# A change to a kernel

A Trainium2 kernel in raw Bass. Each change is traced through the code before it is run; then its result is given, and at the end why.

## The inputs

From the reference program:

~~~python
kernel_name = 'mk_adaln_attn_ffn_d2_seqx_r4_9a46e1'
~~~

The reference program's inputs, by name, type and shape:

~~~text
x: float32 [8, 512, 256]
cond_512: float32 [8, 128]
itok_BxS_0_999: int32 [8, 512]
itok_BxS_0_4: int32 [8, 512]
cond_64: float32 [8, 64]
fside_Bx32_0: float32 [8, 32]
mask_BxS_ik0: int32 [8, 512]
L0_cond_k_aff_w: float32 [256, 128]
L0_cond_k_aff_b: float32 [256]
L0_cond_k_w: float32 [256, 256]
L0_cond_k_b: float32 [256]
L0_cond_o_aff_w: float32 [256, 128]
L0_cond_o_aff_b: float32 [256]
L0_cond_o_w: float32 [256, 256]
L0_cond_o_b: float32 [256]
L0_attn_w_qkv: float32 [768, 256]
L0_attn_b_qkv: float32 [768]
L0_attn_w1_write: float32 [64, 256]
L0_attn_w2_write: float32 [64, 256]
L0_attn_w1_read: float32 [64, 256]
L0_attn_w2_read: float32 [64, 256]
L0_attn_w_out: float32 [256, 256]
L0_attn_b_out: float32 [256]
L0_attn_decay_logits: float32 [16]
L0_attn_bias_scale: float32 [16]
L0_cond2_pw_g: float32 [250, 256]
L0_cond2_pw_b: float32 [250, 256]
L0_cond2_cp_g: float32 [5, 256]
L0_cond2_cp_b: float32 [5, 256]
L0_cond2_tm_g: float32 [5, 256]
L0_cond2_tm_b: float32 [5, 256]
L0_cond2_ms_g: float32 [3, 256]
L0_cond2_ms_b: float32 [3, 256]
L0_cond2_mem_W1: float32 [128, 256]
L0_cond2_mem_b1: float32 [256]
L0_cond2_mem_W2: float32 [256, 256]
L0_cond2_mem_b2: float32 [256]
L0_cond2_mem_g: float32 [256]
L0_cond2_mem_be: float32 [256]
L0_cond2_noi_W1: float32 [64, 256]
L0_cond2_noi_b1: float32 [256]
L0_cond2_noi_W2: float32 [256, 256]
L0_cond2_noi_b2: float32 [256]
L0_cond2_noi_g: float32 [256]
L0_cond2_noi_be: float32 [256]
L0_cond2_res_W1: float32 [32, 256]
L0_cond2_res_b1: float32 [256]
L0_cond2_res_W2: float32 [256, 256]
L0_cond2_res_b2: float32 [256]
L0_cond2_res_g: float32 [256]
L0_cond2_res_be: float32 [256]
L0_cond2_int_W1: float32 [1536, 256]
L0_cond2_int_b1: float32 [256]
L0_cond2_int_W2: float32 [256, 256]
L0_cond2_int_b2: float32 [256]
L0_cond2_int_g: float32 [256]
L0_cond2_int_be: float32 [256]
L0_cond2_aw: float32 [6]
L0_ffn_Wr: float32 [256, 8]
L0_ffn_br: float32 [8]
L0_ffn_W1: float32 [8, 256, 1024]
L0_ffn_b1: float32 [8, 1024]
L0_ffn_W2: float32 [8, 1024, 256]
L0_ffn_b2: float32 [8, 256]
L1_cond_down_project: float32 [256, 64]
L1_cond_down_gamma: float32 [128, 64]
L1_cond_down_beta: float32 [128, 64]
L1_cond_up_project: float32 [64, 256]
L1_cond_up_gamma: float32 [128, 256]
L1_cond_up_beta: float32 [128, 256]
L1_attn_Wq: float32 [256, 256]
L1_attn_bq: float32 [256]
L1_attn_Wk: float32 [256, 256]
L1_attn_bk: float32 [256]
L1_attn_Wv: float32 [256, 256]
L1_attn_bv: float32 [256]
L1_attn_Wo: float32 [256, 256]
L1_attn_bo: float32 [256]
L1_attn_orf: float32 [64, 16]
L1_cond2_W_dec: float32 [128, 7710]
L1_cond2_b_dec: float32 [7710]
L1_cond2_V: float32 [30, 256]
L1_ffn_weight_q: int8 [256, 256]
L1_ffn_weight_scale: float32 [256]
L1_ffn_bias: float32 [256]
~~~

## The kernel

This version passes the check below. Parts that the changes do not touch are left out, as marked.

~~~python
from contextlib import ExitStack
import numpy as np
import concourse.bass as bass
from concourse import mybir
F32 = mybir.dt.float32
BF16 = mybir.dt.bfloat16
I32 = mybir.dt.int32
I8 = mybir.dt.int8
U32 = mybir.dt.uint32
ALU = mybir.AluOpType
ACT = mybir.ActivationFunctionType
X = mybir.AxisListType.X
P = 128
B, S, D = 8, 512, 256
T = S // P
K2 = D // P
H, DH = 16, 16
HG = 4
E, CAP, HID = 8, 80, 1024
SLOTS = E * CAP
# ... lines 21 to 27 left out
NOFF = 6
# ... lines 29 to 36 left out
    out, at = {}, 0
# ... lines 38 to 41 left out
def spread(ap, at, n, step=0):
    dims = [list(d) for d in ap.ap]
    dims.insert(at, [step, n])
    return bass.AP(ap.tensor, ap.offset, dims)
def program(nc, a, out, scratch_kind="Internal", parts="ABC"):
    R0, n0 = offsets(ROWS0)
    R1, n1 = offsets(ROWS1)
    x1_d = nc.dram_tensor("x1_d", [B, P, T, D], F32, kind=scratch_kind).ap()
# ... lines 50 to 57 left out
    with top:
        def sb_in(ctx, name, shape, dt=F32):
            return ctx.enter_context(nc.sbuf_tensor(name, shape, dt))
        bank = [top.enter_context(nc.psum_tensor(f"bank{i}", [P, 512], F32)) for i in range(8)]
        ident = sb_in(top, "ident", [P, P])
# ... lines 63 to 76 left out
            def done(ins):
                n[0] += 1
                ins.then_inc(sem, 1)
                return n[0]
            def settle():
                eng.wait_ge(sem, n[0])
            return done, settle
        if True:
            l0 = ExitStack()
            with l0:
# ... lines 87 to 92 left out
                wint2 = sb("wint2", [P, K2, D])
# ... lines 94 to 108 stand in the diff
                with st:
# ... lines 110 to 118 left out
                    cst = sbt("cst", [P, 8])
# ... lines 120 to 149 left out
                    with sctx:
                        s = Sems(sctx, "s0")
                        with nc.Block() as block:
                            @block.sync
                            def _(sp):
                                for dst, name in ((cond, "cond"), (affw, "affw"), (affb, "affb"), (kow, "kow"),
                                                  (dlr, "dlr"), (cst, "cst"), (ident, "ident")):
                                    sp.dma_start(dst[:], a[name]).then_inc(s("load1"), 16)
                                sp.dma_start(rows[:], spread(a["rows0"], 0, P)).then_inc(s("load1"), 16)
                                for dst, name in ((posd, "posd"), (low, "low"), (w1all, "w1all"), (m1, "m1"), (m2, "m2"),
                                                  (ib1, "ib1"), (wqk, "wqk")):
                                    sp.dma_start(dst[:], a[name]).then_inc(s("load2"), 16)
                                sp.dma_start(mrow[:], spread(a["mrow"], 0, B)).then_inc(s("load2"), 16)
# ... lines 163 to 169 stand in the diff
                                sp.wait_ge(s("drow_ok"), 1)
# ... lines 171 to 177 left out
                                    sp.dma_start(wdec_d[n // K2, :, n % K2, :], wde[:, n % 2, :]).then_inc(s(f"wstored{n % 2}"), 16)
                                sp.wait_ge(s("stored"), 48)
                                sp.wait_ge(s("wstored0"), 8 * B * K2)
                                sp.wait_ge(s("wstored1"), 8 * B * K2)
                                sp.wait_ge(s("load4"), 160)
                                sp.wait_ge(s("load1"), 128)
                                sp.wait_ge(s("load2"), 128)
                                sp.wait_ge(s("load3"), 80)
                            @block.gpsimd
                            def _(pool):
                                pool.memset(ones[:], 1.0).then_inc(s("ones_ok"), 1)
# ... lines 189 to 191 left out
                            def _(pe):
# ... lines 193 to 296 left out
                            def _(dve):
# ... lines 298 to 341 left out
                                done(dve.tensor_tensor(wdiag[:], wdiag[:], spread(low[:], 1, H), ALU.mult))
# ... lines 343 to 348 stand in the diff
                                last.then_inc(s("g1_pre"), 1)
# ... lines 350 to 358 left out
                                for j in range(3):
                                    last = dve.bn_aggr(mmv[:, j, 0:2], mstat[:, j, :])
                                last.then_inc(s("mvar"), 1)
# ... lines 362 to 395 left out
                x1 = sb("x1", [P, T, D])
# ... lines 397 to 399 left out
                kx = sb("kx", [P, T, 2 * D])
# ... lines 401 to 409 left out
                rs = sb("rs", [P, T, H])
# ... lines 411 to 432 stand in the diff
                rsum = sb("rsum", [P, T, H])
                rinv = sb("rinv", [P, T, H])
# ... lines 435 to 441 left out
                aT3 = gbf[:, 0:K2 * S].rearrange("p (m s) -> p m s", m=K2)
# ... lines 443 to 457 stand in the diff
                    with lctx:
# ... lines 459 to 471 left out
                        with nc.Block() as block:
                            @block.sync
                            def _(sp):
                                if b1 is not None:
                                    sp.dma_start(xT, a["xT"][b1].rearrange("p m s -> p m s")).then_inc(s("x_in"), 16)
                                    sp.dma_start(demk[:], spread(prow_d[b1, 0:D], 0, P)).then_inc(s("x_in"), 16)
# ... lines 478 to 487 stand in the diff
                                        sp.wait_ge(s("bf_ok"), 2 * m + 2)
                                        sp.dma_start(buf_d[:, :, m, b3, :].rearrange("e p c -> p e c"),
# ... lines 490 to 492 left out
                                if b3 is not None:
                                    sp.wait_ge(s("x1_out"), 16)
                                    sp.wait_ge(s("out3"), 48)
                            @block.gpsimd
                            def _(pool):
                                def gather(src, dst, k):
                                    for t in range(T):
                                        if k:
                                            pool.wait_ge(s(f"gath{t}"), 16 * k)
                                        pool.indirect_dma_start(
                                            out=dst[:, t, :], out_offset=None, in_=src,
                                            in_offset=bass.IndirectOffsetOnAxis(ap=ids[:, k * T + t:k * T + t + 1].bitcast(U32), axis=0))\
# ... lines 505 to 510 stand in the diff
                                    gather(a["pw"], gac, 0)
# ... lines 512 to 520 stand in the diff
                                    pool.wait_ge(s("z_ok"), T)
                                    tt, ss = gb[:, :, 2 * D:3 * D], gac[:, :, 0:D]
                                    pool.tensor_tensor(tt, nA[:], tt, ALU.mult).then_inc(s("pool_own"), 1)
# ... lines 524 to 529 left out
                                    pool.tensor_tensor(ss, nA[:], ss, ALU.mult).then_inc(s("pool_own"), 1)
                                    pool.wait_ge(s("pool_own"), 2)
# ... lines 532 to 537 stand in the diff
                                    pool.wait_ge(s("sc_wide"), 1)
                                    for d in range(1, 8):
                                        last = pool.tensor_copy(sc[:, :, H - d, 0:H], sc[:, :, d, H - d:2 * H - d])
                                    last.then_inc(s("sc_full"), 1)
# ... lines 542 to 551 left out
                            def _(pe):
# ... lines 553 to 579 left out
                                def router_stream():
# ... lines 581 to 625 left out
# ... lines 626 to 632 stand in the diff
# ... lines 633 to 642 left out
                                def project():
                                    pe.wait_ge(s("c0_ok"), 1)
                                    for t in range(T):
                                        if t >= 2:
                                            pe.wait_ge(s("qk_ev"), t - 1)
                                            pe.wait_ge(s("vl_ok"), t - 1)
# ... lines 649 to 655 stand in the diff
                                        mm.then_inc(s("vl_mm"), 1)
                                        for m in range(K2):
                                            mm = pe.matmul(bq[:], now(m), wqk[:, m, :], start=(m == 0), stop=(m == K2 - 1))
                                        mm.then_inc(s("qk_mm"), 1)
                                def turn_features():
                                    pe.wait_ge(s("qk_ok"), 1)
                                    pe.wait_ge(s("pad_ok"), 1)
                                    for g in range(HG):
                                        for side in range(2):
# ... lines 665 to 667 left out
                                            for t in range(T):
                                                src = qk[:, t, side, HG * g:HG * g + HG, :].rearrange("p h r -> p (h r)")
                                                mm = pe.transpose(bank[n % 4][:, t * P:(t + 1) * P], src, ident[:])
                                            mm.then_inc(s("qkT_mm"), 1)
# ... lines 672 to 702 stand in the diff
# ... lines 703 to 707 left out
                                def values(u):
# ... lines 709 to 726 stand in the diff
                                    project()
# ... lines 728 to 751 stand in the diff
                            def _(act):
                                done, settle = chain_of(act, s("act_own"))
                                def token_stream():
                                    yield AT["kx"]
                                    act.wait_ge(s("kx_half"), 1)
                                    act.copy(kx[:, :, D:2 * D], kx[:, :, 0:D]).then_inc(s("kx_dup"), 1)
                                    yield AT["full"] + 2
                                    act.wait_ge(s("ex_in"), 1)
                                    act.activation(ex[:], ex[:], ACT.Exp, scale=0.25).then_inc(s("ex_ok"), 1)
                                    yield AT["turn1"] + 1
                                    for m in range(K2):
                                        act.wait_ge(s("aT_mm"), m + 1)
                                        act.copy(aT1[:, m, :], bank[SIDE[m]][:]).then_inc(s("aT_ok"), 1)
# ... lines 765 to 772 left out
                                def router_stream():
# ... lines 774 to 805 left out
                                    act.activation(pe8[:, 0], pe8[:, 0], ACT.Exp).then_inc(s("re_ok"), 1)
                                    w = SLOTS // 2
                                    for n in range(4):
                                        yield AT["disp"] + 3 * (n // 2) + n % 2 + 1
                                        act.wait_ge(s("bf_mm"), n + 1)
                                        act.copy(bfT[:, n // 2, (n % 2) * w:(n % 2 + 1) * w], bank[SIDE[n % 2]][:, 0:w]).then_inc(s("bf_ok"), 1)
                                def exps(u):
# ... lines 813 to 817 left out
                                    act.activation(pr[:, u % 3, 0:n], bank[u % 2][:, 0:n], ACT.Exp, bias=nmax[:, u % 4:u % 4 + 1],
                                                   accum_out=rsum[:, i, h:h + 1]).then_inc(s("exp_ok"), 1)
                                def turned(u):
                                    n = (units[u][1] + 1) * P
                                    act.wait_ge(s("turn_mm"), u + 1)
# ... lines 823 to 838 stand in the diff
                                        act.wait_ge(s("qkT_mm"), 2 * g + 1)
# ... lines 840 to 859 stand in the diff
# ... lines 860 to 943 left out
                                def router_stream():
# ... lines 945 to 980 left out
                                    dve.tensor_tensor(q(0), q(0), spread(sm[:, 0], 2, E), ALU.subtract).then_inc(s("re_in"), 1)
# ... lines 982 to 987 left out
                                    for k in range(2):
# ... lines 989 to 994 left out
                                        step(dve.tensor_reduce(ix, q(4), X, ALU.min))
                                        step(dve.tensor_tensor(oh, io, spread(ix, 2, E), ALU.is_equal))
# ... lines 997 to 1003 stand in the diff
                                    for k in range(2):
                                        yield AT["pos"] + 1 + k
                                        at, keep, slot = sm[:, 6 + k], sm[:, 8 + k], sm[:, 10 + k]
# ... lines 1007 to 1021 left out
                                        else:
                                            last.then_inc(s("gi_ok"), 1)
# ... lines 1024 to 1028 left out
                                def features():
                                    for t in range(T):
                                        dve.wait_ge(s("qk_mm"), t + 1)
                                        dve.tensor_tensor(qk[:, t, :, :, 0:DH].rearrange("p s h d -> p (s h) d"),
                                                          bank[2 * (t % 2)][:].rearrange("p (s d) -> p s d", d=DH),
                                                          row("bqk").rearrange("p (s d) -> p s d", d=DH), ALU.add)\
                                            .then_inc(s("qk_ev"), 1)
# ... lines 1036 to 1043 stand in the diff
                                    settle()
# ... lines 1045 to 1048 left out
                                    dve.tensor_reduce(ln[:], lb, X, ALU.add).then_inc(s("len2"), 1)
# ... lines 1050 to 1060 left out
                                    for n in range(4):
                                        line, at = n // 2, DH + NOFF * (n % 2)
                                        src = la[:, :, H * line:H * line + H, :]
                                        if line:
                                            src = src[:, :, :, ::-1]
                                        last = dve.tensor_tensor(qk[:, :, line, :, at:at + NOFF], src, spread(lf[:, n], 3, NOFF), ALU.mult)
                                    last.then_inc(s("qk_ok"), 1)
                                    advance(side, AT["h1"])
                                    for g in (1, 3):
                                        dve.wait_ge(s("qkT_mm"), 2 * g + 1)
# ... lines 1071 to 1115 stand in the diff
                                    token_weights()
                                if b2 is not None:
# ... lines 1118 to 1131 stand in the diff
                if "A" in parts:
# ... lines 1133 to 1214 left out
def layer1(nc, a, out, bank, ident, sb_in, Sems, chain_of, x1_d, gate_d, y_d, prow_d, wdec_d, PR, R1, n1):
    NP = H // 2
# ... lines 1217 to 1219 left out
        sb = lambda name, shape, dt=F32: sb_in(l1, name, shape, dt)
# ... lines 1221 to 1231 left out
        identb = sb("identb1", [P, P], BF16)
        row = lambda f: rows[:, R1[f][0]:R1[f][1]]
# ... lines 1234 to 1527 left out
                                dve.tensor_tensor(v["on"][:, t, :].rearrange("p (h d) -> p h d", d=DH), o[:, :, 0:DH],
                                                  spread(v["den"][:, t, :], 2, DH), ALU.mult).then_inc(s("on_ok"), 1)
# ... lines 1530 to 1560 left out
def layouts(i):
# ... lines 1562 to 1579 left out
    o["obcol"] = i["L0_cond_o_b"].reshape(K2, P).T
    wqkv = i["L0_attn_w_qkv"].T
# ... lines 1582 to 1588 stand in the diff
# ... lines 1589 to 1596 left out
    o["ident"] = np.eye(P, dtype=f)
    o["identb"] = np.eye(P, dtype=mybir.dt.np(BF16))
# ... lines 1599 to 1605 stand in the diff
# ... lines 1606 to 1657 left out
~~~

## The check

Each version is built for the chip and then run in the instruction-level simulator with its race detector on. The run must end, and the outputs must be finite and agree with the reference within bounds. A version can fail by a data race, a semaphore race, a deadlock, NaN or inf, wrong values, a read of memory that it has not written, or a refusal by the build. The simulator fills memory that was never written with NaN and refuses most reads of bytes that still belong to an earlier tile.

## Change 1, to the kernel above

~~~diff
--- before.py
+++ after.py
@@ -94,15 +94,16 @@
                 wr = sb("wr", [P, K2, E])
                 rows = sb("rows", [P, n0])
                 obcol = sb("obcol", [P, K2])
-                tri = sb("tri", [P, P])
-                ones = sb("ones", [P, P])
+                tri = sb("tri", [P, P], BF16)
+                ones = sb("ones", [P, P], BF16)
                 negb = sb("negb", [P, P], BF16)
                 identb = sb("identb", [P, P], BF16)
                 iota = sb("iota", [P, SLOTS])
                 wdiag = sb("wdiag", [P, H, P])
                 facr = sb("facr", [P, H])
                 facw = sb("facw", [P, H])
-                fack = sb("fack", [P, HG, 4])
+                fack = sb("fack", [P, HG, 5])
+                sel = sb("sel", [H // 2, P])
                 sign = sb("sign", [P, 2 * H, NOFF])
                 row = lambda f: rows[:, R0[f][0]:R0[f][1]]
                 st = ExitStack()
@@ -163,7 +164,7 @@
                                 for dst, name in ((dgu, "dgu"), (wdc, "wdc"), (bdc, "bdc"), (bdl, "bdl"), (vv, "vv")):
                                     sp.dma_start(dst[:], a[name]).then_inc(s("load3"), 16)
                                 for dst, name in ((wvl, "wvl"), (wout, "wout"), (wint2, "wint2"), (wr, "wr"),
-                                                  (obcol, "obcol"), (tri, "tri"), (negb, "negb"), (identb, "identb")):
+                                                  (obcol, "obcol"), (sel, "sel"), (tri, "tri"), (negb, "negb"), (identb, "identb")):
                                     sp.dma_start(dst[:], a[name]).then_inc(s("load4"), 16)
                                 sp.dma_start(iota[:], spread(a["iota"], 0, P)).then_inc(s("load4"), 16)
                                 sp.dma_start(sign[:], spread(a["sign"], 0, P)).then_inc(s("load4"), 16)
@@ -343,6 +344,7 @@
                                 done(dve.tensor_tensor(facr[:], facr[:], row("bs"), ALU.mult))
                                 done(dve.tensor_scalar(fack[:, :, 0:3], fack[:, :, 0:3], cst[:, 3:4], cst[:, 2:3], ALU.mult, ALU.add))
                                 done(dve.tensor_copy(fack[:, :, 3], spread(cst[:, 4:5], 1, HG)[:, :, 0]))
+                                done(dve.tensor_copy(fack[:, :, 4], spread(cst[:, 2:3], 1, HG)[:, :, 0]))
                                 dve.wait_ge(s("m1_mm"), 3)
                                 for j in range(3):
                                     last = dve.tensor_tensor(g1[:, j, :], bank[3 + j][0:B, 0:D], mrow[:, j, 0, :], ALU.add)
@@ -411,22 +413,25 @@
                 wo = sb("wo", [P, K2, D])
                 demk = sb("demk", [P, D])
                 pc1 = sb("pc1", [P, 8])
-                xN = sb("xN", [P, T, D])
-                vls = sb("vls", [P, T, 2 * D])
+                pts = kx[:].rearrange("p t f -> p (t f)")[:, 0:T * D].rearrange("p (t f) -> p t f", t=T)
+                vp = sb("vp", [P, T, H // 2, 3 * DH])
+                v_of = lambda t, c: vp[:, t, :, 2 * DH * c:2 * DH * c + DH]
                 att_buf = sb("att_buf", [P, T * 2 * H * 32])
                 qk = att_buf[:].rearrange("p (t s h r) -> p t s h r", t=T, s=2, h=H)
                 pr = att_buf[:, 0:3 * S].rearrange("p (n s) -> p n s", n=3)
                 prT = att_buf[:, 3 * S:6 * S].rearrange("p (n s) -> p n s", n=3)
-                dbias = att_buf[:, 6 * S:8 * S].rearrange("p (n i k) -> p n i k", n=2, k=P)
+                dbias = att_buf[:, 6 * S:6 * S + 2 * P].rearrange("p (n k) -> p n k", k=P)
+                rT = att_buf[0:H // 2, 6 * S + 2 * P:7 * S + 2 * P]
                 qT = sb("qT", [P, HG, S])
-                k0T = sb("k0T", [P, HG, S])
-                k1T = sb("k1T", [P, HG, 2 * P])
-                k2T = sb("k2T", [P, HG, P])
-                kiT = sb("kiT", [P, HG, S])
+                NKB = 4 * (T - 1) + T + 1
+                kk = sb("kk", [P, HG, NKB * P])
+                def blocks(g, at, n):
+                    ap = kk[:, g, at * P:(at + 1) * P]
+                    return ap if n == 1 else bass.AP(ap.tensor, ap.offset, [list(ap.ap[0]), [(T + 1) * P, n], list(ap.ap[-1])])
+                tiles_of = lambda src, n: src[:, 0:P] if n == 1 else src[:, 0:n * P].rearrange("p (n k) -> p n k", k=P)
+                KEYS = ((0, 4, 4), (1, 4, 3), (4, 3, 0), (8, 2, 1), (12, 1, 2))
                 lines = qT[:].rearrange("p g s -> p (g s)")[:, 0:2 * T * 2 * H * NOFF].rearrange("p (n t s c) -> p n t s c", n=2, t=T, c=NOFF)
                 la, lb = lines[:, 0], lines[:, 1]
-                aT2 = k0T[:, 0:K2, :]
-                nA2 = sb("nA2", [P, T, D])
                 ln = sb("ln", [P, T, 2 * H])
                 lf = sb("lf", [P, 4, T, H])
                 nmax = sb("nmax", [P, 4])
@@ -443,15 +448,19 @@
                 hT = gbf[:, K2 * S:2 * K2 * S].rearrange("p (m s) -> p m s", m=K2)
                 cat = sb("cat", [P, 8, S])
                 disp = cat[:].rearrange("p n s -> p (n s)")[:, 0:T * SLOTS].rearrange("p (t c) -> p t c", t=T)
+                aT2 = cat[:].rearrange("p n s -> p (n s)")[:, T * SLOTS:T * SLOTS + K2 * S].rearrange("p (m s) -> p m s", m=K2)
                 nA = sb("nA", [P, T, D])
+                xN = nA
                 nB = sb("nB", [P, T, D])
                 stat = sb("stat", [P, T, 6])
                 mv = sb("mv", [P, T, 4])
                 pe8 = sb("pe8", [P, 8, T, E])
+                picks = sb("picks", [P, T, E], BF16)
                 sm = sb("sm", [P, 16, T])
                 gi = sb("gi", [P, 4, T])
-                units = [(h, i) for h in range(H) for i in (3, 0, 2, 1)]
+                units = [(2 * p + c, i) for p in range(H // 2) for i in (3, 0, 2, 1) for c in range(2)]
                 N = len(units)
+                long_before = [sum(i == T - 1 for _, i in units[0:u]) for u in range(N)]
                 SIDE = (6, 7)
                 def iteration(b1, b2, b3):
                     lctx = ExitStack()
@@ -478,10 +487,12 @@
                                 if b3 is not None:
                                     sp.dma_start(ids[:], a["ids"][b3]).then_inc(s("ids_in"), 16)
                                     sp.dma_start(boff[:], spread(a["boff"][b3, :], 0, P)).then_inc(s("ids_in"), 16)
+                                if b3 is not None:
+                                    sp.dma_start(x1_d[b3], x1[:]).then_inc(s("x1_out"), 16)
+                                    sp.wait_ge(s("ss_ok"), 1)
                                 if b2 is not None:
                                     sp.dma_start(xN[:], a["xN"][b2]).then_inc(s("xn_in"), 16)
                                 if b3 is not None:
-                                    sp.dma_start(x1_d[b3], x1[:]).then_inc(s("x1_out"), 16)
                                     sp.wait_ge(s("gi_ok"), 1)
                                     sp.dma_start(gate_d[b3], gi[:].rearrange("p k t -> p (k t)")).then_inc(s("out3"), 16)
                                     for m in range(K2):
@@ -505,6 +516,9 @@
                                             .then_inc(s(f"gath{t}"), 16)
                                 if b2 is not None:
                                     pool.memset(cT[:, :, 0:1], 0.0).then_inc(s("c0_ok"), 1)
+                                    for t in range(T):
+                                        last = pool.memset(vp[:, t, :, DH:2 * DH], 0.0)
+                                    last.then_inc(s("gap_ok"), 1)
                                     pool.memset(qk[:, :, :, :, 28:32], 0.0).then_inc(s("pad_ok"), 1)
                                 if b3 is not None:
                                     pool.wait_ge(s("ids_in"), 32)
@@ -512,9 +526,10 @@
                                     gather(a["cptm"], gb, 1)
                                 if b2 is not None:
                                     pool.wait_ge(s("vl_ok"), T)
-                                    pool.tensor_tensor(vls[:, :, 0:D], vls[:, :, 0:D], spread(row("bv"), 1, T), ALU.add).then_inc(s("v_ok"), 1)
-                                    pool.wait_ge(s("xn_in"), 16)
-                                    pool.tensor_tensor(xN[:], xN[:], spread(row("bout"), 1, T), ALU.add).then_inc(s("xb_ok"), 1)
+                                    for t in range(T):
+                                        for c in range(2):
+                                            last = pool.tensor_tensor(v_of(t, c), v_of(t, c), row("bv").rearrange("p (n c d) -> p n c d", c=2, d=DH)[:, :, c], ALU.add)
+                                    last.then_inc(s("v_ok"), 1)
                                 if b3 is not None:
                                     for t in range(T):
                                         pool.wait_ge(s(f"gath{t}"), 32)
@@ -532,6 +547,9 @@
                                     pool.tensor_tensor(ss, ss, gac[:, :, D:2 * D], ALU.add).then_inc(s("ss_ok"), 1)
                                     for t in range(T):
                                         pool.dma_reset(range(s(f"gath{t}").num, s(f"gath{t}").num + 1))
+                                if b2 is not None:
+                                    pool.wait_ge(s("xn_in"), 16)
+                                    pool.tensor_tensor(xN[:], xN[:], spread(row("bout"), 1, T), ALU.add).then_inc(s("xb_ok"), 1)
                                 if b1 is not None:
                                     pool.wait_ge(s("sc_low"), 2 * T)
                                     pool.tensor_copy(sc[:, :, 1:8, H:2 * H], sc[:, :, 1:8, 0:H]).then_inc(s("sc_wide"), 1)
@@ -626,7 +644,7 @@
                                     pe.wait_ge(s("pick_ok"), 1)
                                     for t in range(T):
                                         for j in range(t + 1):
-                                            mm = pe.matmul(bank[SIDE[1]][:, t * E:(t + 1) * E], (tri if j == t else ones)[:], pe8[:, 5, j, :],
+                                            mm = pe.matmul(bank[SIDE[1]][:, t * E:(t + 1) * E], (tri if j == t else ones)[:], picks[:, j, :],
                                                            start=(j == 0), stop=(j == t))
                                     mm.then_inc(s("pos_mm"), 1)
                                     w = SLOTS // 2
@@ -649,7 +667,7 @@
                                         bq, bl = bank[2 * (t % 2)], bank[2 * (t % 2) + 1]
                                         now = lambda m: cT[:, m, 1 + t * P:1 + (t + 1) * P]
                                         before = lambda m: cT[:, m, t * P:(t + 1) * P]
-                                        for lo, hi, at in ((0, 320, now), (320, 384, before), (384, 512, now)):
+                                        for lo, hi, at in ((0, 448, now), (448, 512, before)):
                                             for m in range(K2):
                                                 mm = pe.matmul(bl[:, lo:hi], at(m), wvl[:, m, lo:hi],
                                                                start=(m == 0), stop=(m == K2 - 1))
@@ -672,31 +690,24 @@
                                     pe.wait_ge(s("qkT_ok0"), 4)
                                     pe.wait_ge(s("qkT_ok1"), 4)
                                     pe.wait_ge(s("v_ok"), 1)
-                                def incidence(h):
-                                    g, r = h // HG, 32 * (h % HG)
-                                    if h:
-                                        pe.wait_ge(s("dbias_ok"), h)
-                                    for j in range(T):
-                                        mm = pe.matmul(bank[2][:, j * P:(j + 1) * P], qT[r:r + 32, g, j * P:(j + 1) * P],
-                                                       kiT[r:r + 32, g, j * P:(j + 1) * P], start=True, stop=True)
-                                    mm.then_inc(s("inc_mm"), 1)
+                                    pe.wait_ge(s("gap_ok"), 1)
                                 def score(u):
                                     h, i = units[u]
                                     g, r = h // HG, 32 * (h % HG)
+                                    q = qT[r:r + 32, g, i * P:(i + 1) * P]
+                                    if i == T - 1:
+                                        if long_before[u]:
+                                            pe.wait_ge(s("inc_used"), long_before[u])
+                                        if u == N // 2:
+                                            pe.wait_ge(s("att_ok"), 1)
+                                        pe.matmul(bank[2][:, 0:P], q, kk[r:r + 32, g, (NKB - 1) * P:NKB * P], start=True, stop=True)
                                     if u >= 2:
                                         pe.wait_ge(s("exp_ok"), u - 1)
                                     lg = bank[u % 2]
-                                    q = lambda n: qT[r:r + n, g, i * P:(i + 1) * P]
-                                    for j in range(i):
-                                        kk = (k0T, k1T, k2T)[i - 1 - j]
-                                        pe.matmul(lg[:, j * P:(j + 1) * P], q(32), kk[r:r + 32, g, j * P:(j + 1) * P],
-                                                  start=True, stop=True)
-                                    pe.matmul(lg[:, i * P:(i + 1) * P], q(DH), k0T[r:r + DH, g, i * P:(i + 1) * P],
-                                              start=True, stop=False)
+                                    n = min(i + 2, T) * P
+                                    pe.matmul(lg[:, 0:n], q, kk[r:r + 32, g, T * i * P:T * i * P + n], start=True, stop=True)
                                     pe.matmul(lg[:, i * P:(i + 1) * P], identb[:], negb[:], start=False, stop=True)\
                                         .then_inc(s("score_mm"), 1)
-                                    if u % T == T - 1 and h + 1 < H:
-                                        incidence(h + 1)
                                 def turn(u):
                                     h, i = units[u]
                                     pe.wait_ge(s("exp_ok"), u + 1)
@@ -709,18 +720,32 @@
                                     h, i = units[u]
                                     pe.wait_ge(s("prT_ok"), u + 1)
                                     if u == N // 2:
-                                        pe.wait_ge(s("half_ok"), 1)
-                                    o = bank[5][:, i * P + (h % 8) * DH:i * P + (h % 8 + 1) * DH]
+                                        pe.wait_ge(s("raw_ok"), 1)
+                                    p, c = h // 2, h % 2
+                                    r = 32 * (p % HG)
                                     for j in range(i + 1):
-                                        mm = pe.matmul(o, prT[:, u % 3, j * P:(j + 1) * P], vls[:, j, h * DH:(h + 1) * DH],
-                                                       start=(j == 0), stop=(j == i))
+                                        mm = pe.matmul(bank[5][r:r + 32, i * P:(i + 1) * P], vp[:, j, p, DH * c:DH * c + 2 * DH],
+                                                       prT[:, u % 3, j * P:(j + 1) * P], start=(c == 0 and j == 0), stop=(c == 1 and j == i))
                                     mm.then_inc(s("val_mm"), 1)
+                                def turn_sums(c):
+                                    pe.wait_ge(s("rinv_ok"), c + 1)
+                                    pe.wait_ge(s("inc_used"), long_before[N // 2] if c == 0 else H)
+                                    for t in range(T):
+                                        mm = pe.transpose(bank[2][0:H // 2, t * P:(t + 1) * P], rinv[:, t, 8 * c:8 * c + 8], ident[:])
+                                    mm.then_inc(s("rT_mm"), 1)
+                                def broadcast_sums(c):
+                                    pe.wait_ge(s("rT_ok"), c + 1)
+                                    pe.matmul(bank[2][:], sel[:], rT, start=True, stop=True).then_inc(s("rb_mm"), 1)
                                 def unit(u):
                                     turn(u)
                                     if u + 2 < N:
                                         score(u + 2)
                                     if u >= 1:
                                         values(u - 1)
+                                    if u == N // 2 + 1:
+                                        turn_sums(0)
+                                    if u == N // 2 + 2:
+                                        broadcast_sums(0)
                                 side = started(*[g() for g, on in ((router_stream, b3), (token_stream, b1)) if on is not None])
                                 advance(side, AT["x"])
                                 if b2 is not None:
@@ -728,24 +753,18 @@
                                 advance(side, AT["kxmm"])
                                 if b2 is not None:
                                     turn_features()
-                                    incidence(0)
                                     score(0)
                                     score(1)
                                 interleave(unit, side)
                                 if b2 is not None:
-                                    for t in range(T):
-                                        mm = pe.transpose(bank[0][:, t * P:(t + 1) * P], nA2[:, t, 0:P], ident[:])
-                                    mm.then_inc(s("oT_mm"), 1)
+                                    turn_sums(1)
                                     values(N - 1)
-                                    for t in range(T):
-                                        pe.wait_ge(s("att_ok"), t + 1)
-                                        pe.transpose(bank[1][:, t * P:(t + 1) * P], nA2[:, t, P:2 * P], ident[:]).then_inc(s("oT_mm"), 1)
-                                    pe.wait_ge(s("oT_ok"), 1)
+                                    broadcast_sums(1)
+                                    pe.wait_ge(s("att_ok"), 2)
                                     for c in range(2):
-                                        pe.wait_ge(s("oT_ok"), 2 + c)
                                         for t in (2 * c, 2 * c + 1):
                                             for m in range(K2):
-                                                mm = pe.matmul(bank[2 + c][:, (t % 2) * D:(t % 2 + 1) * D], aT2[:, m, t * P:(t + 1) * P],
+                                                mm = pe.matmul(bank[c][:, (t % 2) * D:(t % 2 + 1) * D], aT2[:, m, t * P:(t + 1) * P],
                                                                wout[:, m, :], start=(m == 0), stop=(m == K2 - 1))
                                         mm.then_inc(s("out_mm"), 1)
                             @block.scalar
@@ -823,16 +842,32 @@
                                     if u >= 3:
                                         act.wait_ge(s("val_mm"), u - 2)
                                     act.copy(prT[:, u % 3, 0:n], bank[3 + u % 2][:, 0:n]).then_inc(s("prT_ok"), 1)
+                                def raw_out(c):
+                                    act.wait_ge(s("val_mm"), (c + 1) * N // 2)
+                                    act.copy(aT2[:, c, :], bank[5][:]).then_inc(s("raw_ok"), 1)
+                                def sums_out(c):
+                                    act.wait_ge(s("rT_mm"), c + 1)
+                                    act.copy(rT, bank[2][0:H // 2, :]).then_inc(s("rT_ok"), 1)
                                 def unit(u):
                                     if u + 1 < N:
                                         exps(u + 1)
                                     turned(u)
+                                    if u == N // 2:
+                                        raw_out(0)
+                                    if u == N // 2 + 1:
+                                        sums_out(0)
                                 side = started(*[g() for g, on in ((router_stream, b3), (token_stream, b1)) if on is not None])
                                 advance(side, AT["x"])
                                 if b2 is not None:
                                     for t in range(T):
                                         act.wait_ge(s("vl_mm"), t + 1)
-                                        act.copy(vls[:, t, :], bank[2 * (t % 2) + 1][:]).then_inc(s("vl_ok"), 1)
+                                        bl = bank[2 * (t % 2) + 1]
+                                        act.copy(bass.AP(vp, v_of(t, 0).offset, [list(v_of(t, 0).ap[0]), [3 * DH, H // 2], [2 * DH, 2], [1, DH]]),
+                                                 bl[:, 0:D].rearrange("p (n c d) -> p n c d", c=2, d=DH))
+                                        for dst, src in ((0, D), (64, D + 192), (128, D + 64)):
+                                            n = 128 if dst == 128 else 64
+                                            last = act.copy(pts[:, t, dst:dst + n], bl[:, src:src + n])
+                                        last.then_inc(s("vl_ok"), 1)
                                     act.wait_ge(s("len2"), 1)
                                     act.activation(ln[:], ln[:], ACT.Sqrt).then_inc(s("len_ok"), 1)
                                     for g in (0, 2):
@@ -840,20 +875,16 @@
                                         act.copy(qT[:, g, :], bank[(2 * g) % 4][:]).then_inc(s("qkT_ok0"), 1)
                                         act.wait_ge(s("qkT_mm"), 2 * g + 2)
                                         src = bank[(2 * g + 1) % 4]
-                                        act.activation(k0T[:, g, :], src[:], ACT.Copy, scale=fack[:, g, 0:1])
-                                        act.activation(k1T[:, g, :], src[:, 0:2 * P], ACT.Copy, scale=fack[:, g, 1:2])
-                                        act.activation(k2T[:, g, :], src[:, 0:P], ACT.Copy, scale=fack[:, g, 2:3])
-                                        act.activation(kiT[:, g, :], src[:], ACT.Copy, scale=fack[:, g, 3:4]).then_inc(s("qkT_ok0"), 1)
+                                        for at, n, v in KEYS:
+                                            last = act.activation(blocks(g, at, n), tiles_of(src, n), ACT.Copy, scale=fack[:, g, v:v + 1])
+                                        last.then_inc(s("qkT_ok0"), 1)
                                 advance(side, -1)
                                 if b2 is not None:
                                     exps(0)
                                 interleave(unit, side)
                                 if b2 is not None:
-                                    act.wait_ge(s("oT_mm"), 1)
-                                    act.copy(aT2[:, 0, :], bank[0][:]).then_inc(s("oT_ok"), 1)
-                                    act.wait_ge(s("oT_mm"), 1 + T)
-                                    for c in range(2):
-                                        act.copy(aT2[:, 1, 2 * c * P:2 * (c + 1) * P], bank[1][:, 2 * c * P:2 * (c + 1) * P]).then_inc(s("oT_ok"), 1)
+                                    sums_out(1)
+                                    raw_out(1)
                             @block.vector
                             def _(dve):
                                 done, settle = chain_of(dve, s("dve_own"))
@@ -997,7 +1028,7 @@
                                         if k == 0:
                                             step(dve.tensor_scalar(q(4), oh, -2.0, None, ALU.mult))
                                             step(dve.tensor_tensor(q(3), pk, q(4), ALU.add))
-                                    dve.tensor_tensor(q(5), q(1), q(2), ALU.add).then_inc(s("pick_ok"), 1)
+                                    dve.tensor_tensor(picks[:], q(1), q(2), ALU.add).then_inc(s("pick_ok"), 1)
                                     yield AT["pos"] + 1
                                     dve.wait_ge(s("pos_mm"), 1)
                                     step(dve.tensor_copy(q(6), bank[SIDE[1]][:, 0:T * E].rearrange("p (t e) -> p t e", e=E)))
@@ -1036,8 +1067,8 @@
                                         if t == 0:
                                             advance(side, AT["z"])
                                     dve.wait_ge(s("vl_ok"), T)
-                                    pa = vls[:, :, D:D + P].rearrange("p t (s c) -> p t s c", c=4)
-                                    pb = vls[:, :, D + P:D + 2 * P].rearrange("p t (s c) -> p t s c", c=4)
+                                    pa = pts[:, :, 0:P].rearrange("p t (s c) -> p t s c", c=4)
+                                    pb = pts[:, :, P:2 * P].rearrange("p t (s c) -> p t s c", c=4)
                                     for dst, u, v in ((la, pa, pb), (lb, pb, pa)):
                                         for c, lo, n in ((0, 0, 3), (1, 3, 2), (2, 5, 1)):
                                             done(dve.tensor_tensor(dst[:, :, :, lo:lo + n], spread(u[:, :, :, c], 3, n), v[:, :, :, c + 1:4], ALU.mult))
@@ -1071,45 +1102,38 @@
                                         dve.tensor_copy(qT[:, g, :], bank[(2 * g) % 4][:]).then_inc(s("qkT_ok1"), 1)
                                         dve.wait_ge(s("qkT_mm"), 2 * g + 2)
                                         src = bank[(2 * g + 1) % 4]
-                                        dve.tensor_scalar(k0T[:, g, :], src[:], fack[:, g, 0:1], None, ALU.mult)
-                                        dve.tensor_scalar(k1T[:, g, :], src[:, 0:2 * P], fack[:, g, 1:2], None, ALU.mult)
-                                        dve.tensor_scalar(k2T[:, g, :], src[:, 0:P], fack[:, g, 2:3], None, ALU.mult)
-                                        dve.tensor_scalar(kiT[:, g, :], src[:], fack[:, g, 3:4], None, ALU.mult).then_inc(s("qkT_ok1"), 1)
-                                def diagonal_bias(h):
-                                    dve.wait_ge(s("inc_mm"), h + 1)
-                                    dve.tensor_tensor(dbias[:, h % 2], bank[2][:].rearrange("p (i k) -> p i k", k=P),
-                                                      spread(wdiag[:, h, :], 1, T), ALU.mult).then_inc(s("dbias_ok"), 1)
-                                def heads_out(c):
+                                        for at, n, v in KEYS:
+                                            last = dve.tensor_scalar(blocks(g, at, n), tiles_of(src, n), fack[:, g, v:v + 1], None, ALU.mult)
+                                        last.then_inc(s("qkT_ok1"), 1)
+                                def invert(c):
                                     dve.wait_ge(s("exp_ok"), (c + 1) * N // 2)
-                                    done(dve.reciprocal(rinv[:, :, 8 * c:8 * c + 8], rsum[:, :, 8 * c:8 * c + 8]))
-                                    settle()
-                                    dve.wait_ge(s("val_mm"), (c + 1) * N // 2)
-                                    for t in range(T):
-                                        last = dve.tensor_tensor(nA2[:, t, c * P:(c + 1) * P].rearrange("p (h d) -> p h d", d=DH),
-                                                                 bank[5][:, t * P:(t + 1) * P].rearrange("p (h d) -> p h d", d=DH),
-                                                                 spread(rinv[:, t, 8 * c:8 * c + 8], 2, DH), ALU.mult)
-                                        if c:
-                                            last.then_inc(s("att_ok"), 1)
-                                    if c == 0:
-                                        last.then_inc(s("half_ok"), 1)
+                                    dve.reciprocal(rinv[:, :, 8 * c:8 * c + 8], rsum[:, :, 8 * c:8 * c + 8]).then_inc(s("rinv_ok"), 1)
+                                def divide(c):
+                                    dve.wait_ge(s("raw_ok"), c + 1)
+                                    dve.wait_ge(s("rb_mm"), c + 1)
+                                    dve.tensor_tensor(aT2[:, c, :], aT2[:, c, :], bank[2][:], ALU.mult).then_inc(s("att_ok"), 1)
                                 def unit(u):
                                     h, i = units[u]
-                                    if u % T == 0:
-                                        if u == 0:
-                                            diagonal_bias(0)
-                                        dve.wait_ge(s("dbias_ok"), h + 1)
                                     dve.wait_ge(s("score_mm"), u + 1)
-                                    dg = bank[u % 2][:, i * P:(i + 1) * P]
-                                    done(dve.tensor_tensor(dg, dg, dbias[:, h % 2, i, :], ALU.add))
+                                    lg = bank[u % 2]
+                                    db = dbias[:, u % 2]
+                                    if i == T - 1:
+                                        dve.tensor_tensor(db, bank[2][:, 0:P], wdiag[:, h, :], ALU.mult).then_inc(s("inc_used"), 1)
+                                        dve.wait_ge(s("inc_used"), long_before[u] + 1)
+                                    else:
+                                        done(dve.tensor_tensor(db, lg[:, (i + 1) * P:(i + 2) * P], wdiag[:, h, :], ALU.mult))
+                                        settle()
+                                    dg = lg[:, i * P:(i + 1) * P]
+                                    done(dve.tensor_tensor(dg, dg, db, ALU.add))
                                     settle()
                                     if u >= 4:
                                         dve.wait_ge(s("exp_ok"), u - 3)
-                                    dve.tensor_reduce(nmax[:, u % 4:u % 4 + 1], bank[u % 2][:, 0:(i + 1) * P], X, ALU.max,
+                                    dve.tensor_reduce(nmax[:, u % 4:u % 4 + 1], lg[:, 0:(i + 1) * P], X, ALU.max,
                                                       negate=True).then_inc(s("max_ok"), 1)
-                                    if u % T == T - 1 and h + 1 < H:
-                                        diagonal_bias(h + 1)
                                     if u == N // 2 + 1:
-                                        heads_out(0)
+                                        invert(0)
+                                    if u == N // 2 + 4:
+                                        divide(0)
                                 side = started(*[g() for g, on in ((router_stream, b3), (token_stream, b1)) if on is not None])
                                 advance(side, AT["var1"])
                                 if b1 is not None:
@@ -1118,14 +1142,15 @@
                                     features()
                                 interleave(unit, side)
                                 if b2 is not None:
-                                    heads_out(1)
+                                    invert(1)
+                                    divide(1)
                                     dve.wait_ge(s("xb_ok"), 1)
                                     if b3 is not None:
                                         dve.wait_ge(s("cat_mm"), 2)
                                         dve.wait_ge(s("x1_out"), 16)
                                     for c in range(2):
                                         dve.wait_ge(s("out_mm"), c + 1)
-                                        last = dve.tensor_tensor(x1[:, 2 * c:2 * c + 2, :], bank[2 + c][:].rearrange("p (t f) -> p t f", t=2),
+                                        last = dve.tensor_tensor(x1[:, 2 * c:2 * c + 2, :], bank[c][:].rearrange("p (t f) -> p t f", t=2),
                                                                  xN[:, 2 * c:2 * c + 2, :], ALU.add)
                                     last.then_inc(s("x1_ok"), 1)
                         s.clear()
@@ -1582,7 +1607,7 @@
     bqkv = i["L0_attn_b_qkv"]
     o["wqk"] = tiles(wqkv[:, 0:2 * D])
     o["wvl"] = tiles(np.concatenate([wqkv[:, 2 * D:]] + [i[f"L0_attn_{k}"].T for k in
-                                    ("w1_read", "w1_write", "w2_read", "w2_write")], 1))
+                                    ("w1_read", "w2_read", "w2_write", "w1_write")], 1))
     o["wout"] = tiles(i["L0_attn_w_out"].T)
     dl, bs = i["L0_attn_decay_logits"], i["L0_attn_bias_scale"]
     o["dlr"] = np.concatenate([np.broadcast_to(dl, (P, H)), np.repeat(dl.reshape(HG, HG).T, 32, 0)], 1)
@@ -1599,7 +1624,8 @@
     dist = q[:, None] - q[None, :]
     o["posd"] = np.maximum(dist, 0).astype(f)
     o["low"] = (dist > 0).astype(f)
-    o["tri"] = (dist < 0).astype(f)
+    o["tri"] = (dist < 0).astype(mybir.dt.np(BF16))
+    o["sel"] = np.repeat(np.eye(H // 2, dtype=f), DH, 1)
     o["negb"] = np.where(dist < 0, MASKED, 0.0).astype(mybir.dt.np(BF16))
     o["iota"] = np.arange(SLOTS, dtype=f)
     sg = np.ones((2 * H, NOFF), f)
~~~

### Trace

1. The hunks, in order.
- Stage 0 tiles: `tri` and `ones` become BF16, `fack` grows to 5 columns, and `sel` [8,128] is new.
- Stage 0 sync: `sel` joins the DMAs on `load4`.
- Stage 0 vector: a copy fills `fack[:, :, 4]`.
- Layer tiles: `vls`, `k0T`..`kiT` and `nA2` go. `vp`, `kk`, `rT`, `pts` (in `kx`), `picks` and `long_before` come. `xN` becomes `nA`, `aT2` moves into `cat`, and `units` runs in head pairs.
- Sync: the `xN` load moves behind `ss_ok`.
- Pool: gap memset (`gap_ok`), per-tile bias add (`v_ok`), and the `xN` add moves later.
- PE: `picks`, new `wvl` column ranges, incidence into bank 2 for i == T-1, values into bank 5 by quadrant, `turn_sums`, `broadcast_sums`, output in banks 0 and 1.
- Scalar: `vp`/`pts` copies, `KEYS` copies, `raw_out`, `sums_out`.
- Vector: `picks`, `invert`, `divide`, changed `unit`.
- Layouts: order of `wvl`, BF16 `tri`, new `sel`.

2. Does the `load4` total still match its wait? Before the change, the tuple held wvl, wout, wint2, wr, obcol, tri, negb, identb: 8 DMAs. With iota and sign that is 10, and 10 × 16 = 160. The closing line is `sp.wait_ge(s("load4"), 160)`, printed outside the diff and so unchanged. The tuple now has 9 names, so 11 DMAs give 176. The neighbours match their totals: load1 7+1 = 8 gives 128, load2 7+1 = 8 gives 128, load3 5 gives 80. Only `load4` is short, by 16.

3. Can the early wait be harmless through queue order? All eleven are sync DMAs on one semaphore. The Trainium skill's DMA page says that completion is not FIFO per issuing engine, and that an intermediate count does not tell which bytes have landed. A value of 160 can be formed by increments from all eleven DMAs with 16 engine completions still missing. Those can belong to `sel`, `sign`, `iota` or `tri`. The waits `stored` and `wstored` are on other semaphores. So different increments can meet this wait. The fault stands.

4. Operand layouts of stage 0. `sel` is `np.repeat(np.eye(8), 16, 1)`, shape [8,128], matching the tile. `tri` is BF16 on both sides, so its sync DMA needs no cast. `picks` is BF16 and holds 0 or 1, exact; the matmul accumulates in fp32. Whether `ones` has another, fp32, partner lies in omitted lines.

5. Values. `vp` has 48 columns per pair: head 0 at 0:16, gap 16:32, head 1 at 32:48. For c=0 the stationary slice 0:32 is [v0, 0], and for c=1 the slice 16:48 is [0, v1]. The output goes to quadrant 32·(p%4), with start only at c=0, j=0 and stop at c=1, j=i. `units` puts both c of one (p,i) next to each other, so one group is open at a time per bank and quadrant. Gap zeros are ordered by `gap_ok`. Rows come out as 16·(h%8)+d, which agrees with `sel`. This part is right.

6. Columns of `wvl`. The new order is w1_read 256:320, w2_read 320:384, w2_write 384:448, w1_write 448:512, the last shifted by `before`. The copies put source 256 at 0, source 448 at 64, and source 320:448 at 128. So `pts` holds w1_read, w1_write, w2_read, w2_write. The old order is restored.

7. Key blocks. NKB = 4·3+4+1 = 17. For i=3, blocks 12..15 hold variants 2, 1, 0 and 0: `KEYS` (12,1,2) writes block 12; (4,3,0) with stride 5 writes 4, 9, 14; (8,2,1) writes 8, 13; (0,4,4) writes 0, 5, 10, 15; (1,4,3) writes 1, 6, 11, 16. All 17 are written. For i=0, n=2 reads blocks 0 and 1; for i=3, incidence is block 16. That closes.

8. The half-way point of PE. H=16 and T=4 give N=64, N//2=32. `units[32]` is head 8, i=3, so `score(32)` enters its i == T-1 branch. `long_before[32]` is 8, and `inc_used` reaches 8 at unit 25. Next comes `pe.wait_ge(s("att_ok"), 1)`. Who increments it? The only printed increment is in `divide`, called by the vector queue at `u == N // 2 + 4`, unit 36.

9. Can vector reach unit 36? Its unit 32 begins with `dve.wait_ge(s("score_mm"), 33)`, and the 33rd increment belongs to `score(32)`, which stands behind `att_ok`. `score(32)` is issued in PE `unit(30)`, before `turn_sums(0)` in unit 33 as well, so `rb_mm`, needed by `divide(0)`, cannot come either. PE waits for vector and vector for PE: a deadlock on every schedule, in the first layer iteration with b2.

10. The remaining order. `xN = nA` is loaded after `ss_ok`, behind the pool reads of `nA` shown; whether token work touches `nA` later sits in omitted lines. Final output uses banks 0 and 1 after `att_ok` 2, which implies the last exps and `raw_ok` 2. Nothing earlier is found here.

11. Ranking. Two faults hold: the 160-of-176 wait in stage 0, and the `att_ok` cycle in the layer loop. The first is met before any layer iteration, at the end of the first block, and the race detector is on while the run proceeds. It is a wait that different DMA increments can satisfy. The cycle is certain but lies much later. Should the detector accept the short wait because all increments have arrived by then, the run could not get past `score(32)`. The forecast is a semaphore race on `load4`, with deadlock as the alternative.

Verdict before the run: it fails with a semaphore race (chance of passing: 2 in 100).

### Result

The version failed with a semaphore race.

~~~text
SemaphoreRace: SP (I-127) waits for semaphore $103 s0_load4 >= 160, which can be met by SP (I-78) (incremented it to 96), SP (I-79) (incremented it to 112), SP (I-80) (incremented it to 128), SP (I-81) (incremented it to 144), SP (I-82) (incremented it to 160) and also by SP (I-79) (incremented it to 112), SP (I-80) (incremented it to 128), SP (I-81) (incremented it to 144), SP (I-82) (incremented it to 160), SP (I-83) (incremented it to 176): on hardware the wait may pass after either.
~~~

## Why change 1 failed

Another version passed the same check. Against the failing version:

~~~diff
--- before.py
+++ after.py
@@ -180,7 +180,7 @@
                                 sp.wait_ge(s("stored"), 48)
                                 sp.wait_ge(s("wstored0"), 8 * B * K2)
                                 sp.wait_ge(s("wstored1"), 8 * B * K2)
-                                sp.wait_ge(s("load4"), 160)
+                                sp.wait_ge(s("load4"), 176)
                                 sp.wait_ge(s("load1"), 128)
                                 sp.wait_ge(s("load2"), 128)
                                 sp.wait_ge(s("load3"), 80)
@@ -698,14 +698,14 @@
                                     if i == T - 1:
                                         if long_before[u]:
                                             pe.wait_ge(s("inc_used"), long_before[u])
-                                        if u == N // 2:
+                                        if u == N // 2 + 2 * T:
                                             pe.wait_ge(s("att_ok"), 1)
                                         pe.matmul(bank[2][:, 0:P], q, kk[r:r + 32, g, (NKB - 1) * P:NKB * P], start=True, stop=True)
                                     if u >= 2:
                                         pe.wait_ge(s("exp_ok"), u - 1)
                                     lg = bank[u % 2]
                                     n = min(i + 2, T) * P
-                                    pe.matmul(lg[:, 0:n], q, kk[r:r + 32, g, T * i * P:T * i * P + n], start=True, stop=True)
+                                    pe.matmul(lg[:, 0:n], q, kk[r:r + 32, g, T * i * P:T * i * P + n], start=True, stop=False)
                                     pe.matmul(lg[:, i * P:(i + 1) * P], identb[:], negb[:], start=False, stop=True)\
                                         .then_inc(s("score_mm"), 1)
                                 def turn(u):
@@ -729,7 +729,7 @@
                                     mm.then_inc(s("val_mm"), 1)
                                 def turn_sums(c):
                                     pe.wait_ge(s("rinv_ok"), c + 1)
-                                    pe.wait_ge(s("inc_used"), long_before[N // 2] if c == 0 else H)
+                                    pe.wait_ge(s("inc_used"), H // 2 + 2 if c == 0 else H)
                                     for t in range(T):
                                         mm = pe.transpose(bank[2][0:H // 2, t * P:(t + 1) * P], rinv[:, t, 8 * c:8 * c + 8], ident[:])
                                     mm.then_inc(s("rT_mm"), 1)
~~~

The change adds `(sel, "sel")` to the tuple whose DMAs increment `load4`. The tuple grows from eight names to nine; with `iota` and `sign` that is eleven DMAs, 11 × 16 = 176. The unchanged line `sp.wait_ge(s("load4"), 160)` fitted the earlier ten. All eleven are sync DMAs with no wait between those printed, so 160 can be reached with sixteen of the 176 increments still missing. The message shows this: the wait I-127 can be met by I-78 to I-82, or by I-79 to I-83, the latter reaching 176.

The deciding rule is in the message (a wait that different increments can meet), and the Trainium skill's DMA page supports it: completion is not FIFO per issuing engine, and an intermediate value does not tell which bytes landed.

The first repair hunk raises the wait to 176, the full total, so no subset satisfies it. That is a cure. The earlier kernel was protected by the equality of 160 and its ten DMAs.

Whether stale bytes would appear on a chip in practice is not run.

The trace in hindsight. The forecast was right, decided by steps 2 and 3: 9 + 2 = 11 DMAs, 176 against 160. Step 7 is false twice. "All 17 are written": `KEYS` writes 4+4+3+2+1 = 14 blocks; 2, 3 and 7 are not written, and no score reads them. "variants 2, 1, 0 and 0": block 15 holds variant 4. The `att_ok` cycle of steps 8 and 9 holds in the code, not run; the passing version lacks it, waiting at unit 40 instead of 32. The trace never tested the wide score matmul's `stop=True` or the `turn_sums` wait of 8, both altered by the repair. Steps 4 and 10 left `ones` and the `nA` reads to omitted lines. The result settles the doubt whether the short wait is accepted.

To carry over. When a change adds a DMA to a group that shares one semaphore, recount the group's DMAs times 16 and compare with every wait on that semaphore, including drains that the diff leaves untouched.
